# Int8 cross-attention, mixture of experts, fp8 cross-attention and ternary feed-forward

A Trainium2 kernel in Tile, and a series of changes to it. Each change is traced through the code, then its result is given.

The residual `x` stays in SBUF as `k.x` while four stages run in turn: `xattn_int8`, `moe`, `xattn_fp8` and `ffn_ternary`. TensorE does the products and transposes into PSUM tiles, VectorE and ScalarE evacuate and normalise them, GpSimd does the power and some element-wise steps, and DMAs on the Sync, ScalarE and GpSimd queues move weights and rows. In `moe`, token rows are scattered to expert slots in DRAM, read back by `load_rows`, multiplied by the owner's weights and gathered by `fetch`; its closing part also computes the context keys and values of the next stage. Work is cut into small step functions whose order in the code interleaves independent chains. Tiles share a fixed number of slots per tag, and semaphores derived from each tile's accesses, together with a few manual edges, order the engines.

## The inputs

The reference program's inputs, by name, type and shape:

~~~text
x: float32 [4, 512, 512]
ctx_2048: float32 [4, 512, 512]
g_xattn: float32 [2]
g_ffn: float32 [2]
L0_xattn_wq: float32 [512, 512]
L0_xattn_bq: float32 [512]
L0_xattn_wkv: float32 [1024, 512]
L0_xattn_bkv: float32 [1024]
L0_xattn_wp: float32 [512, 512]
L0_xattn_bp: float32 [512]
L0_ffn_gate_w: float32 [512, 8]
L0_ffn_w1: float32 [8, 512, 448]
L0_ffn_w2: float32 [8, 448, 512]
L0_ffn_w3: float32 [8, 512, 448]
L0_ffn_sw1: float32 [512, 448]
L0_ffn_sw2: float32 [448, 512]
L0_ffn_sw3: float32 [512, 448]
L0_ffn_expert_bias: float32 [8]
L1_xattn_ln_w: float32 [512]
L1_xattn_ln_b: float32 [512]
L1_xattn_wq: float32 [2048, 512]
L1_xattn_wq_scale: float32 []
L1_xattn_q_in_scale: float32 [512]
L1_xattn_wqx: float32 [2048, 512]
L1_xattn_wqx_scale: float32 []
L1_xattn_qx_in_scale: float32 [512]
L1_xattn_wk: float32 [1024, 512]
L1_xattn_wk_scale: float32 []
L1_xattn_k_in_scale: float32 [512]
L1_xattn_wv: float32 [1024, 512]
L1_xattn_wv_scale: float32 []
L1_xattn_v_in_scale: float32 [512]
L1_xattn_w_kv_x: float32 [2048, 512]
L1_xattn_qln_w: float32 [128]
L1_xattn_qln_b: float32 [128]
L1_xattn_kln_w: float32 [128]
L1_xattn_kln_b: float32 [128]
L1_xattn_qxln_w: float32 [128]
L1_xattn_qxln_b: float32 [128]
L1_xattn_kxln_w: float32 [128]
L1_xattn_kxln_b: float32 [128]
L1_xattn_wproj: float32 [512, 4096]
L1_xattn_proj_w_scale: float32 []
L1_xattn_proj_in_scale: float32 []
L1_xattn_proj_smooth: float32 [4096]
L1_ffn_w_gate_up: float32 [2816, 512]
L1_ffn_w_down: float32 [512, 1408]
L1_ffn_norm_weight: float32 [512]
~~~

## The kernel

This version passes the check below. Parts that the changes do not touch are left out, as marked.

~~~python
import math
from contextlib import ExitStack
from functools import partial
import concourse.bass as bass
import concourse.tile as tile
from concourse import mybir
from concourse.bass import ts
from concourse.masks import make_identity
from concourse._compat import with_exitstack
F32 = mybir.dt.float32
BF = mybir.dt.bfloat16
F32R = mybir.dt.float32r
U16 = mybir.dt.uint16
I32 = mybir.dt.int32
AF = mybir.ActivationFunctionType
ALU = mybir.AluOpType
AX = mybir.AxisListType
PSUM = bass.MemoryType.PSUM
P = 128
B, S, D = 4, 512, 512
T = B * S
NT = T // P
TB = S // P
KC = D // P
EPS = 1e-5
MAGIC = 12582912.0
BIG = 3.0e38
H0, DH0 = 16, 32
E, HID, HC = 8, 448, 112
NHC = HID // HC
SLOTS = (2 * T + E * (P - 1)) // P
G, HPG, D1 = 8, 2, 128
FP8_MAX = 448.0
NP = G // 2
HP = 2 * HPG
F, FCH = 1408, 352
NF = F // P
_COLS = [
# ... lines 39 to 43 left out
_ROWS = [
# ... lines 45 to 47 left out
def _offsets(parts):
    out, at = {}, 0
    for name, n in parts:
        out[name] = (at, at + n)
        at += n
    return out, at
COLS, NCOLS = _offsets(_COLS)
ROWS, NROWS = _offsets(_ROWS)
class Kernel:
    def __init__(self, ctx, tc, a, out):
# ... lines 58 to 60 left out
        const = ctx.enter_context(tc.tile_pool(name="const", bufs=1))
        self.const = const
        self.small = ctx.enter_context(tc.tile_pool(name="small", bufs=4))
        self.x = const.tile([P, NT, D], F32, name="x_res")
        xv = a["x"].rearrange("(n p) d -> p n d", p=P)
        self.pcol = const.tile([P, NCOLS], F32, name="pcol_sb")
        self.rows = const.tile([P, NROWS], F32, name="rows_sb")
# ... lines 68 to 71 left out
        self.ident = const.tile([P, P], F32, name="ident")
        make_identity(nc, self.ident)
        self.identb = const.tile([P, P], BF, name="identb")
        nc.vector.tensor_copy(self.identb, self.ident)
        self.ones = const.tile([P, P], F32, name="ones")
        nc.gpsimd.memset(self.ones, 1.0)
        self.neghalf = const.tile([P, 8], F32, name="neghalf")
        nc.gpsimd.memset(self.neghalf, -0.5)
        self.tg = const.tile([P, 4], F32, name="tg")
        nc.scalar.activation(self.tg, self.row("gates"), AF.Tanh)
    def col(self, name):
        lo, hi = COLS[name]
        return self.pcol[:, lo:hi]
    def row(self, name):
        lo, hi = ROWS[name]
        return self.rows[:, lo:hi]
    def spread(self, pool, name):
        v = pool.tile([P, D], F32, name=f"{name}_sb")
        self.nc.sync.dma_start(v, self.a[name].partition_broadcast(P))
        return v
    def evac(self, out, in_):
        self.flip ^= 1
        if self.flip:
            self.nc.vector.tensor_copy(out, in_)
        else:
            self.nc.scalar.copy(out, in_)
    def rsqrt_eps(self, out, var, n):
        nc = self.nc
        ve = self.small.tile([P, n], F32, tag="ve")
        nc.vector.tensor_scalar(ve, var, EPS, None, ALU.add)
        nc.gpsimd.tensor_tensor(out, ve, self.neghalf[:, :n], ALU.pow)
    def layernorm(self, pairs):
        nc, n = self.nc, len(pairs)
        mv = self.small.tile([P, n, 2], F32, tag="ln_mv")
        for i, (_, src) in enumerate(pairs):
            st = self.small.tile([P, 6], F32, tag="ln_st")
            nc.vector.bn_stats(st, src)
            nc.vector.bn_aggr(mv[:, i, :], st)
        rstd = self.small.tile([P, n], F32, tag="ln_rstd")
# ... lines 111 to 115 left out
    def int8_scales(self, s, r, amax):
        nc = self.nc
        nc.vector.tensor_scalar(s, amax, 1.0 / 127.0, 1e-8, ALU.mult, ALU.max)
        nc.vector.reciprocal(r, s)
    def absmax(self, out, src):
        self.nc.vector.tensor_reduce(out, src, AX.X, ALU.max, apply_absolute_value=True)
    def round_codes(self, out, src, r, tmp):
        nc = self.nc
        nc.vector.tensor_scalar(tmp, src, r, MAGIC, ALU.mult, ALU.add)
        nc.vector.tensor_scalar(out, tmp, -MAGIC, None, ALU.add)
    def round_e4m3(self, out, y, e, c, t):
        nc = self.nc
        nc.vector.tensor_scalar(e, y.bitcast(U16), 0x7F80, None, ALU.bitwise_and)
        nc.vector.tensor_scalar(c, e.bitcast(BF), 2.0**-6, 1.5 * 2.0**20, ALU.max, ALU.mult)
        nc.gpsimd.tensor_tensor(t, y, c, ALU.add)
        nc.gpsimd.tensor_tensor(out, t, c, ALU.subtract)
    def normalised(self, hn, ps, heads, sq, ws=None, ws2=None):
        nc = self.nc
        nc.scalar.activation(sq, ps, AF.Square)
        ss = self.small.tile([P, heads], F32, tag="g_ss")
        nc.vector.tensor_reduce(ss, sq, AX.X, ALU.add)
        nc.vector.tensor_scalar(ss, ss, ws2 or 1.0 / D1, EPS, ALU.mult, ALU.add)
        rstd = self.small.tile([P, heads], F32, tag="g_rstd")
        nc.gpsimd.tensor_tensor(rstd, ss, self.neghalf[:, :heads], ALU.pow)
        if ws is not None:
            nc.vector.tensor_scalar(rstd, rstd, ws, None, ALU.mult)
        nc.vector.tensor_tensor(
            hn, ps, rstd[:, :, None].to_broadcast([P, heads, D1]), ALU.mult
        )
    def row_of(self, ps, vec):
        nc = self.nc
        diag = self.small.tile([P, P], F32, tag="diag")
        nc.gpsimd.tensor_scalar(diag, self.ident, vec, 1.0, ALU.mult, ALU.mult)
        nc.tensor.matmul(ps, lhsT=self.ones, rhs=diag, start=True, stop=True)
class Codes:
    def __init__(self, k, pool):
        nc = k.nc
        self.k, self.pool = k, pool
        lo, hi = COLS["q_in"][0], COLS["smooth"][1]
        self.rin = pool.tile([P, hi - lo], F32, name="r_in")
        nc.vector.reciprocal(self.rin, k.pcol[:, lo:hi])
    def place(self, i, dtype, name):
        return self.pool.tile([P, KC, S], dtype, tag=f"g_xq{i}", name=name)
    def tokens(self, b, new_xn, new_tmp, new_ps, pool):
        k, nc = self.k, self.k.nc
        xq = [self.place(i, F32R, f"g_xq{i}_{b}") for i in range(4)]
        got = {}
        def norm():
            xn = new_xn(b)
            k.layernorm([(xn[:, t, :], k.x[:, b * TB + t, :]) for t in range(TB)])
            k.layernorm([(xn[:, t, :], xn[:, t, :]) for t in range(TB)])
            got["xn"] = xn
        def codes(c):
            xn = got["xn"]
            pt = new_ps()
            for t in range(TB):
                nc.tensor.transpose(pt[:, ts(t, P)], xn[:, t, ts(c, P)], k.ident)
            lnT = new_tmp()
            nc.vector.tensor_scalar(
                lnT, pt, k.col("ln_w")[:, c : c + 1], k.col("ln_b")[:, c : c + 1],
                ALU.mult, ALU.add,
            )
            for i in range(4):
                j = i * KC + c
                fp8_codes(k, pool, new_tmp(), xq[i][:, c, :], lnT, self.rin[:, j : j + 1])
        return xq, [norm] + [partial(codes, c) for c in range(KC)]
class Line:
    def __init__(self):
        self.now, self.due, self.steps, self.every = 0, {}, [], 1
    def later(self, ticks, step):
        self.due.setdefault(self.now + ticks, []).append(step)
    def fill(self, steps, every):
        self.steps, self.every = list(steps), every
    def tick(self):
        for step in self.due.pop(self.now, []):
            step()
        if self.steps and self.now % self.every == 0:
            self.steps.pop(0)()
        self.now += 1
    def fill_all(self):
        while self.steps:
            self.steps.pop(0)()
    def drain(self):
        while self.due:
            self.tick()
def xattn_int8(k):
    nc, tc, a = k.nc, k.tc, k.a
    HG = KC
    with ExitStack() as ctx:
        wpool = ctx.enter_context(tc.tile_pool(name="a_w", bufs=1))
        p1 = ctx.enter_context(tc.tile_pool(name="a_1", bufs=1))
        p2 = ctx.enter_context(tc.tile_pool(name="a_2", bufs=2))
        p4 = ctx.enter_context(tc.tile_pool(name="a_4", bufs=4))
        p5 = ctx.enter_context(tc.tile_pool(name="a_5", bufs=5))
        p6 = ctx.enter_context(tc.tile_pool(name="a_6", bufs=6))
        dram = ctx.enter_context(
            tc.tile_pool(name="a_d", bufs=2, space=bass.MemoryType.DRAM)
        )
        ps_m = ctx.enter_context(tc.tile_pool(name="a_psm", bufs=2, space=PSUM))
        ps_s = ctx.enter_context(tc.tile_pool(name="a_pss", bufs=2, space=PSUM))
        ps_t = ctx.enter_context(tc.tile_pool(name="a_pst", bufs=2, space=PSUM))
        ps_o = ctx.enter_context(tc.tile_pool(name="a_pso", bufs=2, space=PSUM))
# ... lines 218 to 220 left out
        wkvT = wpool.tile([P, KC, 2 * D], F32, name="wkvT")
        nc.sync.dma_start(wkvT, a["wkvT"].rearrange("(c p) o -> p c o", p=P))
        ctxTs = {}
        def load_ctx(b):
            ctxTs[b] = p1.tile([P, KC, S], F32, tag="a_ctxT", name=f"a_ctxT{b}")
            nc.sync.dma_start(
                ctxTs[b], a["ctxT"][:, ts(b, S)].rearrange("(c p) t -> p c t", p=P)
            )
        load_ctx(0)
        zero = wpool.tile([P, D], F32, name="zero")
# ... lines 231 to 236 left out
        def coded_weight(name):
            am = k.small.tile([P, KC], F32, tag="w_am")
            ws = []
            for oc in range(KC):
                w = p6.tile([P, D], F32, tag="a_tmp", name=f"raw_{name}{oc}")
# ... lines 242 to 244 left out
            s = wpool.tile([P, KC], F32, name=f"s_{name}")
            r = k.small.tile([P, KC], F32, tag="w_r")
            k.int8_scales(s, r, am)
            codes = p1.tile([P, KC, D], BF, tag="a_xc", name=f"codes_{name}")
            for oc, w in enumerate(ws):
                k.round_codes(codes[:, oc, :], w, r[:, oc : oc + 1], w)
            wT = wpool.tile([P, KC, D], BF, name=f"T_{name}")
            for ic in range(KC):
                pt = ps_m.tile([P, D], BF, tag="ps_m", name=f"ptw_{name}{ic}")
# ... lines 254 to 259 left out
        bq = wpool.tile([P, KC], F32, name="bq_scaled")
        nc.vector.tensor_scalar(bq, k.col("bq"), scale, None, ALU.mult)
        wpT, sp = coded_weight("wp")
        pb = ps_m.tile([P, D], F32, tag="ps_m", name="sp_rows")
        for oc in range(KC):
            k.row_of(pb[:, ts(oc, P)], sp[:, oc : oc + 1])
        sp_row = wpool.tile([P, D], F32, name="sp_row")
        k.evac(sp_row, pb)
        def stacked(name, src, bias, order):
            hl = p2.tile([P, 2, S], F32R, tag="a_hl", name=f"hl_{name}")
# ... lines 270 to 273 left out
            by_half = dram.tile([P, 2, S], F32, tag="a_dhl", name=f"dhl_{name}")
            nc.sync.dma_start(by_half, hl.bitcast(F32))
            made = p2.tile([P, 4, S], F32R, tag=f"a_{name[0]}4", name=f"st_{name}")
# ... lines 277 to 282 left out
        def prepare(b):
            ctxT = ctxTs.pop(b)
            v = p2.tile([P, TB, D], F32, tag="a_v", name=f"a_v{b}")
            xc = p1.tile([P, TB, D], BF, tag="a_xc", name=f"a_xc{b}")
            xcT = p1.tile([P, KC, S], BF, tag="a_xcT", name=f"a_xcT{b}")
            sx = k.small.tile([P, TB], F32, tag="x_s", name=f"a_sx{b}")
            sx_row = p1.tile([P, S], F32, tag="a_sxrow", name=f"a_sxrow{b}")
            def codes():
                xns = [
                    p6.tile([P, D], F32, tag="a_tmp", name=f"a_xn{b}_{t}") for t in range(TB)
                ]
                k.layernorm([(xn, k.x[:, b * TB + t, :]) for t, xn in enumerate(xns)])
                am = k.small.tile([P, TB], F32, tag="x_am")
                for t, xn in enumerate(xns):
                    k.absmax(am[:, t : t + 1], xn)
                rx = k.small.tile([P, TB], F32, tag="x_r")
# ... lines 299 to 301 left out
            def value(t):
                pv = ps_m.tile([P, D], F32, tag="ps_m")
                for ic in range(KC):
                    nc.tensor.matmul(
                        pv, lhsT=ctxT[:, ic, ts(t, P)], rhs=wkvT[:, ic, D : 2 * D],
                        start=(ic == 0), stop=(ic == KC - 1),
                    )
                nc.vector.tensor_tensor(v[:, t, :], pv, bv, ALU.add)
            def turn(ic):
                pt = ps_m.tile([P, S], BF, tag="ps_m")
                for t in range(TB):
                    nc.tensor.transpose(pt[:, ts(t, P)], xc[:, t, ts(ic, P)], k.identb)
                k.evac(xcT[:, ic, :], pt)
            def scales():
                pb = ps_m.tile([P, S], F32, tag="ps_m")
                for t in range(TB):
                    k.row_of(pb[:, ts(t, P)], sx[:, t : t + 1])
                k.evac(sx_row, pb)
# ... lines 320 to 323 left out
        def heads(b, oc, of):
            ctxT, _, xcT, sx_row = of
            got = {}
            def key():
                pk = ps_m.tile([P, S], F32, tag="ps_m")
                for ic in range(KC):
                    nc.tensor.matmul(
                        pk, lhsT=wkvT[:, ic, ts(oc, P)], rhs=ctxT[:, ic, :],
                        start=(ic == 0), stop=(ic == KC - 1),
                    )
                got["k"] = stacked(
                    f"k{b}_{oc}", pk, k.col("bk")[:, oc : oc + 1], (0, 1, 0, 1)
                )
            def query():
                pq = ps_m.tile([P, S], F32, tag="ps_m")
# ... lines 339 to 343 left out
                qs = p6.tile([P, S], F32, tag="a_tmp")
# ... lines 345 to 349 left out
        def attend(line, b, oc, qk, of, batch):
            v = of[1]
            if oc == 0:
                batch["sums"] = p2.tile([P, TB, H0], F32, tag="a_sums", name=f"a_sums{b}")
            sums = batch["sums"]
            oT = p5.tile([P, S], F32, tag="a_oT", name=f"a_oT{b}_{oc}")
            batch["oT", oc] = oT
            got = {}
            def scores(h, qt):
                pss = ps_s.tile([P, S], F32, tag="ps_s")
# ... lines 360 to 363 left out
                nm = k.small.tile([P, 1], F32, tag="nm")
                nc.vector.tensor_reduce(nm, pss, AX.X, ALU.max, negate=True)
                p = p4.tile([P, S], F32, tag="a_p")
# ... lines 367 to 371 left out
            def turn(h, qt):
                half = qt // 2
                if qt % 2 == 0:
                    got["pT", h, half] = p6.tile(
                        [P, TB, 2 * P], F32, tag="a_pT", name=f"a_pT{b}_{oc}_{h}_{half}"
                    )
                p = got.pop(("p", h, qt))
                pt = ps_t.tile([P, TB, P], F32, tag="ps_t")
                for c in range(TB):
                    nc.tensor.transpose(pt[:, c, :], p[:, ts(c, P)], k.ident)
                k.evac(got["pT", h, half][:, :, ts(qt % 2, P)], pt)
            def weigh(half):
                pTs = [got.pop(("pT", h, half)) for h in range(4)]
                po = ps_o.tile([P, 2 * P], F32, tag="ps_o")
                for c in range(TB):
                    for h in range(4):
                        nc.tensor.matmul(
                            po[ts(h, DH0)], lhsT=v[:, c, ts(oc * 4 + h, DH0)],
                            rhs=pTs[h][:, c, :], start=(c == 0), stop=(c == TB - 1),
                        )
                k.evac(oT[:, ts(half, 2 * P)], po)
            def codes(qt):
                pt = ps_m.tile([P, D], F32, tag="ps_m")
                for c in range(KC):
                    nc.tensor.transpose(pt[:, ts(c, P)], batch["oT", c][:, ts(qt, P)], k.ident)
                rs = k.small.tile([P, H0], F32, tag="a_rs")
                nc.vector.reciprocal(rs, sums[:, qt, :])
                o = p6.tile([P, D], F32, tag="a_tmp")
# ... lines 400 to 405 left out
                am = k.small.tile([P, 1], F32, tag="o_am")
                k.absmax(am, o)
                so = k.small.tile([P, 1], F32, tag="o_s")
                ro = k.small.tile([P, 1], F32, tag="o_r")
                k.int8_scales(so, ro, am)
                c8 = p2.tile([P, D], BF, tag="a_oc")
                k.round_codes(c8, o, ro, o)
                got["c8", qt] = c8, so
            def project(qt):
                c8, so = got.pop(("c8", qt))
                pt = ps_m.tile([P, D], BF, tag="ps_m")
                for c in range(KC):
                    nc.tensor.transpose(pt[:, ts(c, P)], c8[:, ts(c, P)], k.identb)
                c8T = p2.tile([P, D], BF, tag="a_ocT")
                k.evac(c8T, pt)
                pp = ps_m.tile([P, D], F32, tag="ps_m")
# ... lines 422 to 426 left out
                y = p6.tile([P, D], F32, tag="a_tmp")
# ... lines 428 to 447 left out
        for b in range(B):
            batch = {}
            for oc in range(HG):
                now, now_of = qk, of
                if oc + 1 < HG:
                    qk, steps = heads(b, oc + 1, of)
                elif b + 1 < B:
                    load_ctx(b + 1)
                    of, steps = prepare(b + 1)
                    qk, more = heads(b + 1, 0, of)
                    steps = steps + more
                else:
                    steps = []
                line.fill(steps, 1)
# ... lines 462 to 464 left out
def moe(k, split, codes8, scratch):
    nc, tc, a = k.nc, k.tc, k.a
    with ExitStack() as ctx:
        p1 = ctx.enter_context(tc.tile_pool(name="m_1", bufs=1))
        p2 = ctx.enter_context(tc.tile_pool(name="m_2", bufs=2))
        p4 = ctx.enter_context(tc.tile_pool(name="m_4", bufs=5))
        p6 = ctx.enter_context(tc.tile_pool(name="m_6", bufs=6))
        ps = ctx.enter_context(tc.tile_pool(name="m_s", bufs=2))
        ps_m = ctx.enter_context(tc.tile_pool(name="m_psm", bufs=2, space=PSUM))
        ps_h = ctx.enter_context(tc.tile_pool(name="m_psh", bufs=4, space=PSUM))
        ps_o = ctx.enter_context(tc.tile_pool(name="m_pso", bufs=2, space=PSUM))
        rows_in = k.slots
        rows_out = tc.dram_tile([SLOTS * P, D], F32, name="slots_out")
        w13 = [p1.tile([P, KC, 2, HID], F32, name=f"m_w13_{j}") for j in range(2)]
        w2 = [p1.tile([HC, NHC, D], F32, name=f"m_w2_{j}") for j in range(2)]
        def load_shared():
            nc.sync.dma_start(w13[1], a["sw13"])
            nc.sync.dma_start(w2[1], a["sw2"])
        gw = p1.tile([P, KC, E], F32, name="gate_w")
        nc.sync.dma_start(gw, a["gate_w"].rearrange("(c p) e -> p c e", p=P))
        load_shared()
        def iota(shape, name, pattern):
            v = p1.tile(shape, F32, name=name)
            nc.gpsimd.iota(
                v, pattern=pattern, base=0, channel_multiplier=0,
                allow_small_or_imprecise_dtypes=True,
            )
            return v
        iota8 = iota([P, E], "iota8", [[1, E]])
        iota_s = iota([1, SLOTS], "iota_s", [[1, SLOTS]])
        before = p1.tile([P, P], F32, name="before")
# ... lines 496 to 499 left out
        csum = [p1.tile([P, 8 + NT, E], F32, name=f"csum{j}") for j in range(2)]
        esum = [p1.tile([P, 4 + E], F32, name=f"esum{j}") for j in range(2)]
# ... lines 502 to 505 left out
        lg = p1.tile([P, NT, E], F32, name="logits")
        for b in range(B):
            xn.append(p6.tile([P, TB, D], F32, tag="m_big", name=f"m_xn{b}"))
            xT.append(codes8.place(b, F32, f"m_xT{b}"))
        for b in range(B):
            k.layernorm([(xn[b][:, t, :], k.x[:, b * TB + t, :]) for t in range(TB)])
            for c in range(KC):
                pt = ps_m.tile([P, S], F32, tag="ps_m")
                for t in range(TB):
                    nc.tensor.transpose(pt[:, ts(t, P)], xn[b][:, t, ts(c, P)], k.ident)
                k.evac(xT[b][:, c, :], pt)
            pg = ps_m.tile([P, TB, E], F32, tag="ps_m")
# ... lines 518 to 524 left out
        def shared(b):
            h = p6.tile([HC, NHC, S], F32, tag="m_big", name=f"m_h{b}")
            for m in range(NHC):
                pu = ps_h.tile([HC, S], F32, tag="ps_h")
                pw = ps_h.tile([HC, S], F32, tag="ps_h")
                for half, pp in enumerate((pu, pw)):
                    for c in range(KC):
                        nc.tensor.matmul(
                            pp, lhsT=w13[1][:, c, half, ts(m, HC)], rhs=xT[b][:, c, :],
                            start=(c == 0), stop=(c == KC - 1),
                        )
                sl = p4.tile([P, S], F32, tag="m_row", name=f"m_sl{b}_{m}")
                nc.scalar.activation(sl[:HC], pu, AF.Silu)
                nc.vector.tensor_tensor(h[:, m, :], sl[:HC], pw, ALU.mult)
            for t in range(TB):
                po = ps_o.tile([P, D], F32, tag="ps_o")
                for m in range(NHC):
                    nc.tensor.matmul(
                        po, lhsT=h[:, m, ts(t, P)], rhs=w2[1][:, m, :],
                        start=(m == 0), stop=(m == NHC - 1),
                    )
                xt = k.x[:, b * TB + t, :]
                nc.vector.scalar_tensor_tensor(xt, po, k.tg[:, 2:3], xt, ALU.mult, ALU.add)
        def bc(col):
            return col[:, :, None].to_broadcast([P, NT, E])
        def by_expert(name):
            return p1.tile([P, NT, E], F32, name=name)
        def by_token(name):
            return p1.tile([P, NT], F32, name=name)
# ... lines 554 to 583 left out
        pt = ps_m.tile([P, 2, NT, E], F32, tag="ps_m", name="r_counts")
# ... lines 585 to 596 left out
        nt = p1.tile([P, E], F32, name="r_nt")
# ... lines 598 to 612 left out
        ends = p1.tile([1, SLOTS, E], F32, name="r_ends")
# ... lines 614 to 617 left out
        owner = p1.tile([1, SLOTS], F32, name="r_owner")
        nc.vector.tensor_reduce(owner, ends, AX.X, ALU.add)
        owners = p1.tile([1, SLOTS], I32, name="r_owners")
        nc.vector.tensor_scalar(owners, owner, E - 1.0, None, ALU.min)
        where, score = [], []
        for r, hot in enumerate(hots):
# ... lines 624 to 627 left out
            posi = p1.tile([P, NT], I32, name=f"r_posi{r}")
# ... lines 629 to 633 left out
            score.append(s)
        def at_rows(of, r, n):
            return bass.IndirectOffsetOnAxis(ap=where[r][:, n : n + 1], axis=0)
        scatters = []
        for n in range(NT):
            for r in range(2):
                row = p4.tile([P, D], F32, tag="m_row", name=f"m_row{n}_{r}")
# ... lines 641 to 651 left out
        def load(s):
            e = got["e", s] = nc.values_load(
                owners[:, s : s + 1], engines=(mybir.EngineType.SP,), min_val=0, max_val=E - 1,
                skip_runtime_bounds_check_because="it is at most E - 1 by construction",
            )
            got["new", s] = None if s < 2 else e != got["e", s - 2]
            nc.sync.dma_start(w13[s % 2], a["w13"][e], cond=got["new", s])
        def load_rows(s):
            work = p6.tile([P, 4, D], F32, tag="m_big", name=f"m_work{s}")
            rows = nc.scalar.dma_start(work[:, 0, :], rows_in[ts(s, P), :])
            for scatter in scatters:
                tc.add_manual_dep(
                    rows.ins, scatter.name,
                    mybir.DependencyInfo(mybir.DependencyClass.Sync, mybir.DependencyReason.DATA),
                    reason="any of them may write a row of the slot",
                )
            got["work", s] = work
        def load_down(s):
            nc.sync.dma_start(w2[s % 2], a["w2"][got["e", s]], cond=got["new", s])
        def turn_in(s):
            work = got["work", s]
            pt = ps_m.tile([P, KC, P], F32, tag="ps_m")
            for c in range(KC):
                nc.tensor.transpose(pt[:, c, :], work[:, 0, ts(c, P)], k.ident)
            k.evac(work[:, 1, :].rearrange("p (c t) -> p c t", c=KC), pt)
        def up(s):
            work, w = got["work", s], w13[s % 2]
            pu = ps_h.tile([P, HID], F32, tag="ps_h")
            pw = ps_h.tile([P, HID], F32, tag="ps_h")
            for c in range(KC):
                for half, pp in enumerate((pu, pw)):
                    nc.tensor.matmul(
                        pp, lhsT=work[:, 1, ts(c, P)], rhs=w[:, c, half, :],
                        start=(c == 0), stop=(c == KC - 1),
                    )
            nc.scalar.activation(work[:, 2, 0:HID], pu, AF.Silu)
            nc.vector.tensor_tensor(work[:, 2, 0:HID], work[:, 2, 0:HID], pw, ALU.mult)
        def turn_hidden(s):
            work = got["work", s]
            pt = ps_m.tile([P, NHC, P], F32, tag="ps_m")
            for m in range(NHC):
                nc.tensor.transpose(pt[:HC, m, :], work[:, 2, ts(m, HC)], k.ident)
            k.evac(work[:HC, 3, :].rearrange("p (c t) -> p c t", c=NHC), pt[:HC])
        def down(s):
            work, w = got.pop(("work", s)), w2[s % 2]
            po = ps_o.tile([P, D], F32, tag="ps_o")
            for m in range(NHC):
                nc.tensor.matmul(
                    po, lhsT=work[:HC, 3, ts(m, P)], rhs=w[:, m, :],
                    start=(m == 0), stop=(m == NHC - 1),
                )
            y = p4.tile([P, D], F32, tag="m_row", name=f"m_y{s}")
            nc.scalar.activation(y, po, AF.Copy, scale=k.tg[:, 2:3])
            nc.scalar.dma_start(rows_out[ts(s, P), :], y)
# ... lines 706 to 713 left out
        for s in range(SLOTS):
# ... lines 715 to 725 left out
            for _ in range(-(-len(split) // (SLOTS - s))):
                split.pop(0)(ps)
        ctxT = []
        for b in range(B):
            ctxT.append(p6.tile([P, KC, S], F32, tag="m_big", name=f"m_ctxT{b}"))
            nc.sync.dma_start(
                ctxT[b], a["ctxT"][:, ts(b, S)].rearrange("(c p) t -> p c t", p=P)
            )
        kaff = p1.tile([P, 2], F32, name="kx_affine")
        for j, name in enumerate(("kxln_w", "kxln_b")):
            nc.vector.tensor_scalar(
                kaff[:, j : j + 1], k.col(name), 1.0 / math.sqrt(D1), None, ALU.mult
            )
        def fetch(n):
            for r in range(2):
                y = p4.tile([P, D], F32, tag="m_row", name=f"m_got{n}_{r}")
                nc.gpsimd.indirect_dma_start(y, None, rows_out, at_rows(where, r, n))
                xt = k.x[:, n, :]
                nc.vector.tensor_tensor(xt, xt, y, ALU.add)
        def context(i):
            w = p6.tile([P, KC, 512], F32, tag="m_big", name=f"m_wx{i}")
            nc.sync.dma_start(w, a["w_kvx"][i])
            for c in range(KC):
                centred(k, w[:, c, 0:256], 2)
            for b in range(B):
                for t in range(TB):
                    pk = ps_h.tile([P, 2 * 2, D1], F32, tag="ps_h")
                    for c in range(KC):
                        nc.tensor.matmul(
                            pk, lhsT=ctxT[b][:, c, ts(t, P)], rhs=w[:, c, :],
                            start=(c == 0), stop=(c == KC - 1),
                        )
                    hn = p4.tile([P, 2, 2, D1], F32, tag="m_row", name=f"m_hn{i}_{b}_{t}")
                    k.normalised(hn[:, 0], pk[:, 0:2, :], 2, hn[:, 1])
                    kv = p4.tile([P, 2, 2, D1], F32, tag="m_row", name=f"m_kv{i}_{b}_{t}")
                    nc.scalar.copy(kv[:, 1], pk[:, 2:4, :])
                    pt = ps_m.tile([P, 2, P], F32, tag="ps_m")
                    for h in range(2):
                        nc.tensor.transpose(pt[:, h, :], hn[:, 0, h, :], k.ident)
                    nc.vector.tensor_scalar(
                        kv[:, 0], pt, kaff[:, 0:1], kaff[:, 1:2], ALU.mult, ALU.add
                    )
                    nc.sync.dma_start(scratch["kx"][b, i, t], kv)
                yield
        def new_xn(b):
            return p6.tile([P, TB, D], F32, tag="m_big", name=f"g_xn{b}")
        def new_tmp():
            return p4.tile([P, S], F32, tag="m_row", name="m_tmp")
        def new_ps():
            return ps_m.tile([P, S], F32, tag="ps_m", name="m_ps")
        for n in range(TB):
            fetch(n)
        first, steps = codes8.tokens(0, new_xn, new_tmp, new_ps, p2)
        rest = list(range(TB, NT))
        n = 0
        for i in range(NP):
            for _ in context(i):
                n += 1
                if n >= 3 and steps:
                    steps.pop(0)()
                elif rest:
                    for _ in range(2):
                        if rest:
                            fetch(rest.pop(0))
        return first
def centred(k, w, heads):
    nc = k.nc
    wv = w.rearrange("p (h d) -> p h d", d=D1)
    m = k.small.tile([P, heads], F32, tag="s_mean")
    nc.vector.tensor_reduce(m, wv, AX.X, ALU.add)
    nc.vector.tensor_scalar(m, m, -1.0 / D1, None, ALU.mult)
    nc.vector.tensor_tensor(wv, wv, m[:, :, None].to_broadcast([P, heads, D1]), ALU.add)
def split_weights(k):
    nc, tc, a = k.nc, k.tc, k.a
    s = {
        "q": tc.dram_tile([NP, P, KC, 2, 512], F32, name="s_q"),
        "qx": tc.dram_tile([NP, P, KC, 2, 512], F32, name="s_qx"),
        "kv": tc.dram_tile([NP, P, KC, 2, 512], F32, name="s_kv"),
        "kx": tc.dram_tile([B, NP, TB, P, 2, 2, D1], F32, name="s_kx"),
        "proj": tc.dram_tile([NP, 2, HP, P, 2, 512], F32, name="s_proj"),
    }
    def scaled(out, raw, name, c):
        nc.vector.tensor_scalar(out, raw, k.col(name)[:, c : c + 1], None, ALU.mult)
    def halves(pool, raw, to):
        hl = pool.tile([P, 2, 512], F32R, tag="s_hl")
        nc.scalar.copy(hl[:, 0, :], raw)
        nc.gpsimd.tensor_tensor(hl[:, 1, :], raw, hl[:, 0, :].bitcast(F32), ALU.subtract)
        nc.sync.dma_start(to, hl.bitcast(F32))
    def fetch(pool, of):
        raw = pool.tile([P, 512], F32, tag="s_raw")
        nc.sync.dma_start(raw, of)
        return raw
    def query(name, i, c, pool):
        raw = fetch(pool, a[f"w_{name}"][i, :, c, :])
        scaled(raw, raw, f"{name}_in", c)
        centred(k, raw, HP)
        halves(pool, raw, s[name][i, :, c])
    def key_value(i, c, pool):
        raw = fetch(pool, a["w_kv"][i, :, c, :])
        scaled(raw[:, 0:256], raw[:, 0:256], "k_in", c)
        scaled(raw[:, 256:512], raw[:, 256:512], "v_in", c)
        centred(k, raw[:, 0:256], 2)
        halves(pool, raw, s["kv"][i, :, c])
    def project(i, src, h, pool):
        halves(pool, fetch(pool, a["w_proj"][i, src, h]), s["proj"][i, src, h])
# ... lines 831 to 837 left out
def xattn_fp8(k, scratch, codes8, sources):
    nc, tc, a = k.nc, k.tc, k.a
    with ExitStack() as ctx:
        p1 = ctx.enter_context(tc.tile_pool(name="g_1", bufs=1))
        p2 = ctx.enter_context(tc.tile_pool(name="g_2", bufs=2))
        p3 = ctx.enter_context(tc.tile_pool(name="g_3", bufs=3))
        p4 = ctx.enter_context(tc.tile_pool(name="g_4", bufs=4))
        p5 = ctx.enter_context(tc.tile_pool(name="g_5", bufs=5))
        p6 = ctx.enter_context(tc.tile_pool(name="g_6", bufs=6))
        ps_p = ctx.enter_context(tc.tile_pool(name="g_psp", bufs=2, space=PSUM))
        ps_s = ctx.enter_context(tc.tile_pool(name="g_pss", bufs=2, space=PSUM))
        ps_t = ctx.enter_context(tc.tile_pool(name="g_pst", bufs=2, space=PSUM))
        ps_o = ctx.enter_context(tc.tile_pool(name="g_pso", bufs=2, space=PSUM))
# ... lines 851 to 853 left out
        for name in ("wq_s", "wqx_s", "wk_s"):
            ws[name] = k.row(name)
            ws2[name] = p1.tile([P, 1], F32, name=f"{name}2")
            nc.vector.tensor_tensor(ws2[name], ws[name], ws[name], ALU.mult)
            nc.vector.tensor_scalar(ws2[name], ws2[name], 1.0 / D1, None, ALU.mult)
        gain = p1.tile([P, 1], F32, name="out_gain")
        nc.vector.tensor_tensor(gain, k.row("pin_s"), k.row("pw_s"), ALU.mult)
        nc.vector.tensor_tensor(gain, gain, k.tg[:, 1:2], ALU.mult)
        kaff = p1.tile([P, 2], F32, name="k_affine")
        for i, name in enumerate(("kln_w", "kln_b")):
            nc.vector.tensor_scalar(kaff[:, i : i + 1], k.col(name), scale, None, ALU.mult)
        def new_xn(b):
            return p3.tile([P, TB, D], F32, tag="g_pT", name=f"g_xn{b}")
        def new_tmp():
            return p5.tile([P, S], F32, tag="g_tmp", name="g_tmp")
        def new_ps():
            return ps_p.tile([P, S], F32, tag="ps_p", name="g_ps")
        def tokens(b):
            return codes8.tokens(b, new_xn, new_tmp, new_ps, p2)
        def load_w(source, i, tag):
            made = []
            for c in range(KC):
                w = p6.tile([P, 2, 512], F32R, tag="g_w", name=f"g_w{source}{tag}_{c}")
                nc.sync.dma_start(w.bitcast(F32), scratch[source][i, :, c])
                made.append(w)
            return made
        def normalised(ps, heads, w_scale, hn):
            sq = p5.tile([P, heads, D1], F32, tag="g_tmp")
            k.normalised(hn, ps, heads, sq, ws[w_scale], ws2[w_scale])
        def project_in(b, i, src, sources):
            tag = f"{b}_{i}_{src}"
            qT = p2.tile([P, HP, S], F32, tag="g_qT", name=f"g_qT{tag}")
            kT = p2.tile([P, 2, S], F32, tag="g_kT", name=f"g_kT{tag}")
            v = p2.tile([P, TB, 2 * D1], F32, tag="g_v", name=f"g_v{tag}")
            got = {}
            def multiply_q(t):
                if t == 0:
                    got["q"] = load_w("qx" if src else "q", i, tag)
                pq = ps_p.tile([P, HP, D1], F32, tag="ps_p")
# ... lines 893 to 899 left out
                hn = p5.tile([P, HP, D1], F32, tag="g_tmp")
                normalised(pq, HP, "wqx_s" if src else "wq_s", hn)
                got["hq", t] = hn
            def turn_q(t):
                hn = got.pop(("hq", t))
                pt = ps_t.tile([P, HP, P], F32, tag="ps_t")
                for h in range(HP):
                    nc.tensor.transpose(pt[:, h, :], hn[:, h, :], k.ident)
                n = "qxln" if src else "qln"
                nc.scalar.activation(
                    qT[:, :, ts(t, P)], pt, AF.Identity,
                    scale=k.col(f"{n}_w"), bias=k.col(f"{n}_b"),
                )
            def multiply_kv(t):
                pk = ps_p.tile([P, 2 * 2, D1], F32, tag="ps_p")
                if t == 0:
                    got["kv"] = load_w("kv", i, tag)
                for half, of in ((0, 2), (1, 3)):
                    for c in range(KC):
                        for part in range(2):
                            nc.tensor.matmul(
                                pk[:, ts(half, 2), :], lhsT=sources[of][:, c, ts(t, P)],
                                rhs=got["kv"][c][:, part, ts(half, 256)],
                                start=(c == 0 and part == 0),
                                stop=(c == KC - 1 and part == 1),
                            )
                hn = p5.tile([P, 2, D1], F32, tag="g_tmp")
                normalised(pk[:, 0:2, :], 2, "wk_s", hn)
                got["hk", t] = hn
                vt = v[:, t, :].rearrange("p (h d) -> p h d", d=D1)
                nc.scalar.activation(vt, pk[:, 2:4, :], AF.Copy, scale=k.row("wv_s"))
            def turn_k(t):
                hn = got.pop(("hk", t))
                pt = ps_t.tile([P, 2, P], F32, tag="ps_t")
                for h in range(2):
                    nc.tensor.transpose(pt[:, h, :], hn[:, h, :], k.ident)
                nc.vector.tensor_scalar(
                    kT[:, :, ts(t, P)], pt, kaff[:, 0:1], kaff[:, 1:2], ALU.mult, ALU.add
                )
            steps = [partial(f, t) for t in range(TB) for f in (multiply_q, turn_q)]
            if src:
                kv = scratch["kx"][b, i]
                for h in range(2):
                    nc.sync.dma_start(
                        kT[:, h, :].rearrange("p (t s) -> p t s", t=TB),
                        kv[:, :, 0, h].rearrange("t p s -> p t s"),
                    )
                nc.sync.dma_start(
                    v, kv[:, :, 1].rearrange("t p h d -> p t (h d)")
                )
            else:
                steps += [partial(f, t) for t in range(TB) for f in (multiply_kv, turn_k)]
            return (qT, kT, v), steps
        def attend(line, b, i, src, qkv):
            qT, kT, v = qkv
            got, codes = {}, []
            wp = []
            for h in range(HP):
                w = p4.tile([P, 2, 512], F32R, tag="g_wp", name=f"g_wp{b}_{i}_{src}_{h}")
                nc.sync.dma_start(w.bitcast(F32), scratch["proj"][i, src, h])
                wp.append(w)
            def scores(n, h, qt):
                pss = ps_s.tile([P, S], F32, tag="ps_s")
                nc.tensor.matmul(
                    pss, lhsT=qT[:, h, ts(qt, P)], rhs=kT[:, h // HPG, :], start=True, stop=True
                )
                nm = k.small.tile([P, 1], F32, tag="nm")
                nc.vector.tensor_reduce(nm, pss, AX.X, ALU.max, negate=True)
                p = p3.tile([P, S], F32, tag="g_p")
                sm = k.small.tile([P, 1], F32, tag="g_sm")
                nc.scalar.activation(p, pss, AF.Exp, bias=nm, accum_out=sm)
                rs = k.small.tile([P, 1], F32, tag="g_rs")
# ... lines 972 to 974 left out
            def turn(n, h, qt):
                if qt == 0:
                    got["pT"] = p3.tile([P, TB, S], F32, tag="g_pT", name=f"g_pT{b}_{i}_{src}_{h}")
                p = got.pop(n)
                pt = ps_t.tile([P, TB, P], F32, tag="ps_t")
                for c in range(TB):
                    nc.tensor.transpose(pt[:, c, :], p[:, ts(c, P)], k.ident)
                k.evac(got["pT"][:, :, ts(qt, P)], pt)
                if qt == TB - 1:
                    got["full", h] = got.pop("pT")
            def weigh(h):
                pT = got.pop(("full", h))
                po = ps_o.tile([P, S], F32, tag="ps_o")
# ... lines 988 to 992 left out
                cq = p5.tile([P, S], F32R, tag="g_cq", name=f"g_cq{b}_{i}_{src}{h}")
# ... lines 994 to 996 left out
            def project_out(t):
                po = ps_o.tile([P, D], F32, tag="ps_o")
# ... lines 999 to 1033 left out
def fp8_codes(k, pool, t, out, src, r):
    nc = k.nc
    y = pool.tile([P, S], BF, tag="f_y")
    nc.vector.tensor_scalar(y, src, r, FP8_MAX, ALU.mult, ALU.min)
    nc.vector.tensor_scalar(y, y, -FP8_MAX, None, ALU.max)
    e = pool.tile([P, S], U16, tag="f_e")
    c = pool.tile([P, S], BF, tag="f_c")
    k.round_e4m3(out, y, e, c, t)
def ffn_ternary(k):
    nc, tc, a = k.nc, k.tc, k.a
    out = k.out.rearrange("(n p) d -> p n d", p=P)
    with ExitStack() as ctx:
        p1 = ctx.enter_context(tc.tile_pool(name="f_1", bufs=1))
        p2 = ctx.enter_context(tc.tile_pool(name="f_2", bufs=2))
        ps_t = ctx.enter_context(tc.tile_pool(name="f_pst", bufs=2, space=PSUM))
        ps_g = ctx.enter_context(tc.tile_pool(name="f_psg", bufs=4, space=PSUM))
        ps_o = ctx.enter_context(tc.tile_pool(name="f_pso", bufs=2, space=PSUM))
        norm_w = k.spread(p1, "norm_w")
        def ternary(name, n, cols):
            codes = p1.tile([P, n, cols], BF, name=f"codes_{name}")
            inv = p1.tile([P, 1], F32, name=f"inv_{name}")
            part = p1.tile([P, n], F32, name=f"part_{name}")
            raws = []
            for i in range(n):
                w = p1.tile([P, cols], F32, tag=f"raw_{name}{i}", name=f"raw_{name}{i}")
# ... lines 1059 to 1063 left out
            tot = p1.tile([P, 1], F32, name=f"tot_{name}")
            nc.vector.tensor_reduce(tot, part, AX.X, ALU.add)
            pm = ps_o.tile([P, 1], F32, tag="ps_o")
            nc.tensor.matmul(pm, lhsT=k.ones, rhs=tot, start=True, stop=True)
            mean = p1.tile([P, 1], F32, name=f"mean_{name}")
# ... lines 1069 to 1071 left out
            sc = p1.tile([P, 1], F32, name=f"sc_{name}")
# ... lines 1073 to 1081 left out
        inv_dg = p1.tile([P, 1], F32, name="inv_dg")
        nc.vector.tensor_tensor(inv_dg, inv_d, k.tg[:, 3:4], ALU.mult)
        def token_codes(codes, src, tmp, gain, tag):
            am = k.small.tile([P, 1], F32, tag=f"{tag}_am")
            k.absmax(am, src)
            r = k.small.tile([P, 1], F32, tag=f"{tag}_r")
# ... lines 1088 to 1090 left out
            dq = k.small.tile([P, 1], F32, tag=f"{tag}_dq")
# ... lines 1092 to 1095 left out
        def enter(n):
            xt = k.x[:, n, :]
            xn = p2.tile([P, D], F32, tag="t_xn")
            k.layernorm([(xn, xt)])
            sqr = p2.tile([P, D], F32, tag="t_sq")
            ms = k.small.tile([P, 1], F32, tag="t_ms")
            nc.scalar.activation(sqr, xn, AF.Square, accum_out=ms)
            nc.vector.tensor_scalar(ms, ms, 1.0 / D, None, ALU.mult)
            rr = k.small.tile([P, 1], F32, tag="t_rr")
            k.rsqrt_eps(rr, ms, 1)
            nc.vector.scalar_tensor_tensor(xn, xn, rr, norm_w, ALU.mult, ALU.mult)
            xc = p2.tile([P, D], BF, tag="t_xc")
            dq = token_codes(xc, xn, sqr, inv_g, "tx")
            pt = ps_t.tile([P, D], BF, tag="ps_t")
            for c in range(KC):
                nc.tensor.transpose(pt[:, ts(c, P)], xc[:, ts(c, P)], k.identb)
            xcT = p2.tile([P, D], BF, tag="t_xcT")
            k.evac(xcT, pt)
            return xcT, dq
        def widen(xcT, dq):
            hid = p2.tile([P, F], F32, tag="t_hid")
            for j in range(F // FCH):
                pg = ps_g.tile([P, FCH], F32, tag="ps_g")
                pu = ps_g.tile([P, FCH], F32, tag="ps_g")
# ... lines 1120 to 1125 left out
                gt = p2.tile([P, FCH], F32, tag="t_gt")
                nc.scalar.activation(gt, pg, AF.Relu, scale=dq)
                ut = p2.tile([P, FCH], F32, tag="t_ut")
                nc.vector.scalar_tensor_tensor(ut, pu, dq, gt, ALU.mult, ALU.mult)
                nc.gpsimd.tensor_tensor(hid[:, ts(j, FCH)], ut, gt, ALU.mult)
            tmp = p2.tile([P, F], F32, tag="t_tmp")
            hc = p2.tile([P, F], BF, tag="t_hc")
            dq2 = token_codes(hc, hid, tmp, inv_dg, "th")
            return hc, dq2
        def leave(n, hc, dq2):
            xt = k.x[:, n, :]
            hcT = p2.tile([P, NF, P], BF, tag="t_hcT")
            for f0, f1 in ((0, 8), (8, NF)):
                pt = ps_t.tile([P, f1 - f0, P], BF, tag="ps_t")
# ... lines 1140 to 1142 left out
            po = ps_o.tile([P, D], F32, tag="ps_o")
# ... lines 1144 to 1148 left out
            y = p2.tile([P, D], F32, tag="t_y")
# ... lines 1150 to 1161 left out
def kernel_body(ctx: ExitStack, tc: tile.TileContext, a: dict, out: bass.AP):
    k = Kernel(ctx, tc, a, out)
    xattn_int8(k)
    scratch, split = split_weights(k)
    with tc.tile_pool(name="codes", bufs=1) as pool:
        codes8 = Codes(k, pool)
        first = moe(k, split, codes8, scratch)
        xattn_fp8(k, scratch, codes8, first)
    ffn_ternary(k)
# ... lines 1171 to 1174 left out
    def cols(v, n):
        return v.reshape(n, P).T
# ... lines 1177 to 1195 left out
    def lin(w):
        return w.reshape(NP, -1, KC, P).transpose(0, 3, 2, 1)
    def up(w1, w3):
        w = np.stack([w1, w3], axis=-2)
        return np.moveaxis(w.reshape(*w.shape[:-3], KC, P, 2, HID), -4, -3)
    def down(w):
        return np.moveaxis(w.reshape(*w.shape[:-2], NHC, HC, D), -3, -2)
# ... lines 1203 to 1224 left out
def kernel(**inputs):
# ... lines 1226 to 1230 left out
    for name, v in arrays.items():
        t = nc.dram_tensor(name, v.shape, mybir.dt.from_np(v.dtype), kind="ExternalInput")
        a[name[3:-5]] = t.ap()
    out = nc.dram_tensor("out_0_dram", (T, D), F32, kind="ExternalOutput").ap()
# ... lines 1235 to 1239 left out
~~~

## The check

Each version is built for the chip and then run in the instruction-level simulator with its race detector on. The run must end, and the outputs must be finite and agree with the reference within bounds. A version can fail by a data race (a PSUM bank conflict among them), a semaphore race, a deadlock, NaN or inf, wrong values, a read of memory that it has not written, or a refusal by the build. The simulator fills memory that was never written with NaN and refuses most reads of bytes that still belong to an earlier tile. Tile gives a tile its slot at its first write; tiles of one tag take their slots in the order in which the code first writes them, while other ready work may be reordered; a deadlock over slots is found when the kernel is built.

## Change 1, to the kernel above

~~~diff
--- before.py
+++ after.py
@@ -198,6 +198,14 @@
     def drain(self):
         while self.due:
             self.tick()
+def staggered(pairs):
+    steps, last = [], None
+    for first, second in pairs:
+        steps.append(first)
+        if last:
+            steps.append(last)
+        last = second
+    return steps + [last]
 def xattn_int8(k):
     nc, tc, a = k.nc, k.tc, k.a
     HG = KC
@@ -936,7 +944,7 @@
                 nc.vector.tensor_scalar(
                     kT[:, :, ts(t, P)], pt, kaff[:, 0:1], kaff[:, 1:2], ALU.mult, ALU.add
                 )
-            steps = [partial(f, t) for t in range(TB) for f in (multiply_q, turn_q)]
+            pairs = [(partial(multiply_q, t), partial(turn_q, t)) for t in range(TB)]
             if src:
                 kv = scratch["kx"][b, i]
                 for h in range(2):
@@ -948,8 +956,8 @@
                     v, kv[:, :, 1].rearrange("t p h d -> p t (h d)")
                 )
             else:
-                steps += [partial(f, t) for t in range(TB) for f in (multiply_kv, turn_k)]
-            return (qT, kT, v), steps
+                pairs += [(partial(multiply_kv, t), partial(turn_k, t)) for t in range(TB)]
+            return (qT, kT, v), staggered(pairs)
         def attend(line, b, i, src, qkv):
             qT, kT, v = qkv
             got, codes = {}, []
~~~

The change adds `staggered`, with which `project_in` of `xattn_fp8` places each `turn_q` or `turn_k` after the next multiply step instead of directly after its own. Two things are to be checked: whether the five `g_tmp` slots cover an `hn` kept across the following multiply, and whether every part of `qT` and `kT` is still written before `attend` reads it.

In `multiply_q` the `g_tmp` tile `hn` goes to `k.normalised`, which first writes `sq`, also of tag `g_tmp`, reads it in its `tensor_reduce`, and only then writes `hn`. `staggered` yields multiply 0, multiply 1, turn 0, multiply 2, turn 1 and so on. While one `hn` waits, the next multiply writes one `sq` and one `hn`; then the turn reads the waiting `hn` for the last time. Two `hn` and one `sq` are three tiles against `bufs=5`. A `codes` step of `tokens` takes `g_tmp` tiles too, but it needs `lnT` and one temporary at a time, and with two waiting `hn` that is four. The keys `("hq", t)` and `("hk", t)` differ for each t, so no kept tile is overwritten in `got`.

Each pass appends `first` and, from the second pass on, the kept `last`; `return steps + [last]` adds the final turn. Four pairs give 8 steps for `src` and eight pairs give 16 otherwise, as many as the earlier lists, and the final step is still `turn_q` or `turn_k` at t = 3. `tick` and `fill_all` empty a list of equal length at the same points, so every column block of `qT` and `kT` is written before `scores` reads it.

Verdict: it passes the check.

Result: the version passed the check.

## Change 2, to the kernel above

~~~diff
--- before.py
+++ after.py
@@ -467,7 +467,7 @@
     with ExitStack() as ctx:
         p1 = ctx.enter_context(tc.tile_pool(name="m_1", bufs=1))
         p2 = ctx.enter_context(tc.tile_pool(name="m_2", bufs=2))
-        p4 = ctx.enter_context(tc.tile_pool(name="m_4", bufs=5))
+        p4 = ctx.enter_context(tc.tile_pool(name="m_4", bufs=7))
         p6 = ctx.enter_context(tc.tile_pool(name="m_6", bufs=6))
         ps = ctx.enter_context(tc.tile_pool(name="m_s", bufs=2))
         ps_m = ctx.enter_context(tc.tile_pool(name="m_psm", bufs=2, space=PSUM))
~~~

The change raises `bufs` of the `m_4` pool in `moe` from 5 to 7, so the tag `m_row` has two more slots. Two things are to be checked: whether the larger pool fits in SBUF beside the other open pools, and whether the ScalarE queue keeps an order in which no `load_rows` DMA waits on scatters that need a later `Silu` of `shared`.

An `m_row` tile is `[P, D]` in F32, 2 KiB per partition, so seven take 14 KiB. Beside them stand `x_res` with 32 KiB, the four `g_xq` tiles with 32, `w13` with 28, `w2` with 16, `f_y`, `f_e` and `f_c` twice with 6, six `m_big` with 48, and `s_hl` and `s_raw` twice with 12. That is 188 KiB. The Trainium skill's SBUF page gives about 208 KiB usable, and the other printed tiles are small: four `diag` buffers make 2 KiB, two `csum` 1.5 KiB, `r_ends` 1.2 KiB. The pool fits.

Every `rows` DMA carries a `Sync` edge from each entry of `scatters`, so it enters the ScalarE queue after all of them. Slots of `m_row` go out in code order, so a `row` tile can wait only for an `m_row` tile written earlier in the code. If that is an `sl`, its `Silu` was placed before the scatter, hence before the DMA. A later `sl` never holds back an earlier `row`, and seven slots only make waits rarer.

Verdict: it passes the check.

Result: the version passed the check.

## Change 3, on top of change 1

~~~diff
--- before.py
+++ after.py
@@ -475,7 +475,7 @@
     with ExitStack() as ctx:
         p1 = ctx.enter_context(tc.tile_pool(name="m_1", bufs=1))
         p2 = ctx.enter_context(tc.tile_pool(name="m_2", bufs=2))
-        p4 = ctx.enter_context(tc.tile_pool(name="m_4", bufs=5))
+        p4 = ctx.enter_context(tc.tile_pool(name="m_4", bufs=7))
         p6 = ctx.enter_context(tc.tile_pool(name="m_6", bufs=6))
         ps = ctx.enter_context(tc.tile_pool(name="m_s", bufs=2))
         ps_m = ctx.enter_context(tc.tile_pool(name="m_psm", bufs=2, space=PSUM))
@@ -530,6 +530,7 @@
                         start=(c == 0), stop=(c == KC - 1),
                     )
             k.evac(lg[:, ts(b, TB), :], pg)
+        silus = []
         def shared(b):
             h = p6.tile([HC, NHC, S], F32, tag="m_big", name=f"m_h{b}")
             for m in range(NHC):
@@ -542,7 +543,7 @@
                             start=(c == 0), stop=(c == KC - 1),
                         )
                 sl = p4.tile([P, S], F32, tag="m_row", name=f"m_sl{b}_{m}")
-                nc.scalar.activation(sl[:HC], pu, AF.Silu)
+                silus.append(nc.scalar.activation(sl[:HC], pu, AF.Silu).ins)
                 nc.vector.tensor_tensor(h[:, m, :], sl[:HC], pw, ALU.mult)
             for t in range(TB):
                 po = ps_o.tile([P, D], F32, tag="ps_o")
@@ -673,6 +674,13 @@
                     mybir.DependencyInfo(mybir.DependencyClass.Sync, mybir.DependencyReason.DATA),
                     reason="any of them may write a row of the slot",
                 )
+            tc.add_manual_dep(
+                rows.ins, silus[B * NHC - NHC - 1].name,
+                mybir.DependencyInfo(
+                    mybir.DependencyClass.NoSync, mybir.DependencyReason.SCHED_ONLY
+                ),
+                reason="order of ScalarE's queue",
+            )
             got["work", s] = work
         def load_down(s):
             nc.sync.dma_start(w2[s % 2], a["w2"][got["e", s]], cond=got["new", s])
@@ -750,31 +758,36 @@
                 nc.gpsimd.indirect_dma_start(y, None, rows_out, at_rows(where, r, n))
                 xt = k.x[:, n, :]
                 nc.vector.tensor_tensor(xt, xt, y, ALU.add)
-        def context(i):
+        def context_weights(i):
             w = p6.tile([P, KC, 512], F32, tag="m_big", name=f"m_wx{i}")
             nc.sync.dma_start(w, a["w_kvx"][i])
             for c in range(KC):
                 centred(k, w[:, c, 0:256], 2)
-            for b in range(B):
-                for t in range(TB):
-                    pk = ps_h.tile([P, 2 * 2, D1], F32, tag="ps_h")
-                    for c in range(KC):
-                        nc.tensor.matmul(
-                            pk, lhsT=ctxT[b][:, c, ts(t, P)], rhs=w[:, c, :],
-                            start=(c == 0), stop=(c == KC - 1),
-                        )
-                    hn = p4.tile([P, 2, 2, D1], F32, tag="m_row", name=f"m_hn{i}_{b}_{t}")
-                    k.normalised(hn[:, 0], pk[:, 0:2, :], 2, hn[:, 1])
-                    kv = p4.tile([P, 2, 2, D1], F32, tag="m_row", name=f"m_kv{i}_{b}_{t}")
-                    nc.scalar.copy(kv[:, 1], pk[:, 2:4, :])
-                    pt = ps_m.tile([P, 2, P], F32, tag="ps_m")
-                    for h in range(2):
-                        nc.tensor.transpose(pt[:, h, :], hn[:, 0, h, :], k.ident)
-                    nc.vector.tensor_scalar(
-                        kv[:, 0], pt, kaff[:, 0:1], kaff[:, 1:2], ALU.mult, ALU.add
+            return w
+        def context(i, b, t, w):
+            got = []
+            def multiply():
+                pk = ps_h.tile([P, 2 * 2, D1], F32, tag="ps_h")
+                for c in range(KC):
+                    nc.tensor.matmul(
+                        pk, lhsT=ctxT[b][:, c, ts(t, P)], rhs=w[:, c, :],
+                        start=(c == 0), stop=(c == KC - 1),
                     )
-                    nc.sync.dma_start(scratch["kx"][b, i, t], kv)
-                yield
+                hn = p4.tile([P, 2, 2, D1], F32, tag="m_row", name=f"m_hn{i}_{b}_{t}")
+                k.normalised(hn[:, 0], pk[:, 0:2, :], 2, hn[:, 1])
+                kv = p4.tile([P, 2, 2, D1], F32, tag="m_row", name=f"m_kv{i}_{b}_{t}")
+                nc.scalar.copy(kv[:, 1], pk[:, 2:4, :])
+                got.extend((hn, kv))
+            def turn():
+                hn, kv = got
+                pt = ps_m.tile([P, 2, P], F32, tag="ps_m")
+                for h in range(2):
+                    nc.tensor.transpose(pt[:, h, :], hn[:, 0, h, :], k.ident)
+                nc.vector.tensor_scalar(
+                    kv[:, 0], pt, kaff[:, 0:1], kaff[:, 1:2], ALU.mult, ALU.add
+                )
+                nc.sync.dma_start(scratch["kx"][b, i, t], kv)
+            return multiply, turn
         def new_xn(b):
             return p6.tile([P, TB, D], F32, tag="m_big", name=f"g_xn{b}")
         def new_tmp():
@@ -785,16 +798,22 @@
             fetch(n)
         first, steps = codes8.tokens(0, new_xn, new_tmp, new_ps, p2)
         rest = list(range(TB, NT))
-        n = 0
+        w = context_weights(0)
+        pairs = []
         for i in range(NP):
-            for _ in context(i):
-                n += 1
-                if n >= 3 and steps:
+            for b in range(B):
+                pairs += [context(i, b, t, w) for t in range(TB)]
+            if i + 1 < NP:
+                w = context_weights(i + 1)
+        for n, step in enumerate(staggered(pairs)):
+            step()
+            if n % 8 == 7:
+                if n >= 3 * 8 and steps:
                     steps.pop(0)()
-                elif rest:
-                    for _ in range(2):
-                        if rest:
-                            fetch(rest.pop(0))
+                for _ in range(2 if n < 3 * 8 else 1):
+                    if rest:
+                        fetch(rest.pop(0))
+        assert not steps and not rest
         return first
 def centred(k, w, heads):
     nc = k.nc
~~~

The change gives `m_row` seven slots, orders the `load_rows` DMAs after a `Silu` of `shared`, and splits `context` into staggered multiply and turn steps with weights requested separately. Two things are to be checked: whether `silus[B * NHC - NHC - 1]` exists and can precede every `rows` DMA, and whether `g_xn0` gets an `m_big` slot without needing `m_row` tiles written after those of `codes`.

Each call of `shared` appends `NHC` = 4 entries, so `silus[B * NHC - NHC - 1]` is index 11, the last `Silu` of the third call. It reads `pu`, made from `w13[1]` and `xT[b]`, which no `rows` DMA writes. The edge closes no circle.

All four `context_weights` calls run before any step, the first ahead of the loop that builds `pairs` and three in it. First writes of `m_big` are therefore `m_ctxT0` to `m_ctxT3`, `m_wx0` to `m_wx3`, then `g_xn0`. Of six slots the contexts keep four. `m_wx2` follows `m_wx0` after multiplies 0 to 15; `m_wx3` needs `m_wx1` freed by multiplies 16 to 31; `g_xn0` stands behind `m_wx3`.

From k = 1 on, multiply k runs at n = 2k - 1, so `norm` comes after multiply 16 (n = 31) and the first `codes` after multiply 20 (n = 39). Its `lnT` needs `g_xn0`. The `hn` of multiply 21 is a later `m_row` tile and waits behind `lnT`. Unread, the `pk` tiles of multiplies 21 to 24 fill four `ps_h` slots, and multiply 25 cannot start. `m_wx1` stays held, so `m_wx3`, `g_xn0` and `lnT` never come.

Verdict: it deadlocks.

Result: the version deadlocked.

~~~text
DeadlockException: Deadlock detected!
Tile m_wx3_8776 (needed by I-8777, InstDMACopy from kernel.py::763) is waiting for a slot of tag 'm_big' of pool 'm_6' (bufs=6); all of that tag's slots are held by m_ctxT0_8667, m_ctxT1_8669, m_ctxT2_8671, m_ctxT3_8673, m_wx1_8740, m_wx2_8758.
Tile pk_9516 (needed by I-9517, InstMatmult from kernel.py::772) is waiting for a slot of tag 'ps_h' of pool 'm_psh' (bufs=4); all of that tag's slots are held by pk_9379, pk_9399, pk_9419, pk_9439.
If the tiles on a line above must be live at the same time, raise bufs= for their tag or give some of them another tag.
  line 1262, in kernel: with tile.TileContext(nc) as tc:
~~~

## Change 4, on top of change 1

~~~diff
--- before.py
+++ after.py
@@ -475,8 +475,8 @@
     with ExitStack() as ctx:
         p1 = ctx.enter_context(tc.tile_pool(name="m_1", bufs=1))
         p2 = ctx.enter_context(tc.tile_pool(name="m_2", bufs=2))
-        p4 = ctx.enter_context(tc.tile_pool(name="m_4", bufs=5))
-        p6 = ctx.enter_context(tc.tile_pool(name="m_6", bufs=6))
+        p4 = ctx.enter_context(tc.tile_pool(name="m_4", bufs=4))
+        p6 = ctx.enter_context(tc.tile_pool(name="m_6", bufs=7))
         ps = ctx.enter_context(tc.tile_pool(name="m_s", bufs=2))
         ps_m = ctx.enter_context(tc.tile_pool(name="m_psm", bufs=2, space=PSUM))
         ps_h = ctx.enter_context(tc.tile_pool(name="m_psh", bufs=4, space=PSUM))
@@ -530,6 +530,7 @@
                         start=(c == 0), stop=(c == KC - 1),
                     )
             k.evac(lg[:, ts(b, TB), :], pg)
+        silus = []
         def shared(b):
             h = p6.tile([HC, NHC, S], F32, tag="m_big", name=f"m_h{b}")
             for m in range(NHC):
@@ -542,7 +543,7 @@
                             start=(c == 0), stop=(c == KC - 1),
                         )
                 sl = p4.tile([P, S], F32, tag="m_row", name=f"m_sl{b}_{m}")
-                nc.scalar.activation(sl[:HC], pu, AF.Silu)
+                silus.append(nc.scalar.activation(sl[:HC], pu, AF.Silu).ins)
                 nc.vector.tensor_tensor(h[:, m, :], sl[:HC], pw, ALU.mult)
             for t in range(TB):
                 po = ps_o.tile([P, D], F32, tag="ps_o")
@@ -673,6 +674,13 @@
                     mybir.DependencyInfo(mybir.DependencyClass.Sync, mybir.DependencyReason.DATA),
                     reason="any of them may write a row of the slot",
                 )
+            tc.add_manual_dep(
+                rows.ins, silus[B * NHC - NHC - 1].name,
+                mybir.DependencyInfo(
+                    mybir.DependencyClass.NoSync, mybir.DependencyReason.SCHED_ONLY
+                ),
+                reason="order of ScalarE's queue",
+            )
             got["work", s] = work
         def load_down(s):
             nc.sync.dma_start(w2[s % 2], a["w2"][got["e", s]], cond=got["new", s])
@@ -750,31 +758,36 @@
                 nc.gpsimd.indirect_dma_start(y, None, rows_out, at_rows(where, r, n))
                 xt = k.x[:, n, :]
                 nc.vector.tensor_tensor(xt, xt, y, ALU.add)
-        def context(i):
+        def context_weights(i):
             w = p6.tile([P, KC, 512], F32, tag="m_big", name=f"m_wx{i}")
             nc.sync.dma_start(w, a["w_kvx"][i])
             for c in range(KC):
                 centred(k, w[:, c, 0:256], 2)
-            for b in range(B):
-                for t in range(TB):
-                    pk = ps_h.tile([P, 2 * 2, D1], F32, tag="ps_h")
-                    for c in range(KC):
-                        nc.tensor.matmul(
-                            pk, lhsT=ctxT[b][:, c, ts(t, P)], rhs=w[:, c, :],
-                            start=(c == 0), stop=(c == KC - 1),
-                        )
-                    hn = p4.tile([P, 2, 2, D1], F32, tag="m_row", name=f"m_hn{i}_{b}_{t}")
-                    k.normalised(hn[:, 0], pk[:, 0:2, :], 2, hn[:, 1])
-                    kv = p4.tile([P, 2, 2, D1], F32, tag="m_row", name=f"m_kv{i}_{b}_{t}")
-                    nc.scalar.copy(kv[:, 1], pk[:, 2:4, :])
-                    pt = ps_m.tile([P, 2, P], F32, tag="ps_m")
-                    for h in range(2):
-                        nc.tensor.transpose(pt[:, h, :], hn[:, 0, h, :], k.ident)
-                    nc.vector.tensor_scalar(
-                        kv[:, 0], pt, kaff[:, 0:1], kaff[:, 1:2], ALU.mult, ALU.add
+            return w
+        def context(i, b, t, w):
+            got = []
+            def multiply():
+                pk = ps_h.tile([P, 2 * 2, D1], F32, tag="ps_h")
+                for c in range(KC):
+                    nc.tensor.matmul(
+                        pk, lhsT=ctxT[b][:, c, ts(t, P)], rhs=w[:, c, :],
+                        start=(c == 0), stop=(c == KC - 1),
                     )
-                    nc.sync.dma_start(scratch["kx"][b, i, t], kv)
-                yield
+                hn = p4.tile([P, 2, 2, D1], F32, tag="m_row", name=f"m_hn{i}_{b}_{t}")
+                k.normalised(hn[:, 0], pk[:, 0:2, :], 2, hn[:, 1])
+                kv = p4.tile([P, 2, 2, D1], F32, tag="m_row", name=f"m_kv{i}_{b}_{t}")
+                nc.scalar.copy(kv[:, 1], pk[:, 2:4, :])
+                got.extend((hn, kv))
+            def turn():
+                hn, kv = got
+                pt = ps_m.tile([P, 2, P], F32, tag="ps_m")
+                for h in range(2):
+                    nc.tensor.transpose(pt[:, h, :], hn[:, 0, h, :], k.ident)
+                nc.vector.tensor_scalar(
+                    kv[:, 0], pt, kaff[:, 0:1], kaff[:, 1:2], ALU.mult, ALU.add
+                )
+                nc.sync.dma_start(scratch["kx"][b, i, t], kv)
+            return multiply, turn
         def new_xn(b):
             return p6.tile([P, TB, D], F32, tag="m_big", name=f"g_xn{b}")
         def new_tmp():
@@ -785,16 +798,22 @@
             fetch(n)
         first, steps = codes8.tokens(0, new_xn, new_tmp, new_ps, p2)
         rest = list(range(TB, NT))
-        n = 0
+        w = context_weights(0)
+        pairs = []
         for i in range(NP):
-            for _ in context(i):
-                n += 1
-                if n >= 3 and steps:
+            for b in range(B):
+                pairs += [context(i, b, t, w) for t in range(TB)]
+            if i + 1 < NP:
+                w = context_weights(i + 1)
+        for n, step in enumerate(staggered(pairs)):
+            step()
+            if n % 8 == 7:
+                if n >= 3 * 8 and steps:
                     steps.pop(0)()
-                elif rest:
-                    for _ in range(2):
-                        if rest:
-                            fetch(rest.pop(0))
+                for _ in range(2 if n < 3 * 8 else 1):
+                    if rest:
+                        fetch(rest.pop(0))
+        assert not steps and not rest
         return first
 def centred(k, w, heads):
     nc = k.nc
~~~

The change sets `m_row` to four slots and `m_big` to seven, adds a `Silu`-to-`rows` ordering edge, and splits `context` into staggered steps with weights requested separately. Two things are to be checked: whether `g_xn0` gets an `m_big` slot without needing `m_row` tiles written after those of `codes`, and whether four `m_row` slots serve two `hn`/`kv` pairs plus `fetch` and `codes`.

`context_weights` is called for all four i before any step, once ahead of the loop that builds `pairs` and three times in it, so `m_big` tiles are first written as `m_ctxT0` to `m_ctxT3`, `m_wx0` to `m_wx3`, then `g_xn0`. Seven slots take the contexts and three weights. `m_wx3` follows `m_wx0` after multiplies 0 to 15. `g_xn0` then needs `m_wx1` freed, which takes multiplies 16 to 31.

Two `hn`/`kv` pairs fill the four `m_row` slots whenever n % 8 == 7, the last step apart. A turn writes no new `m_row` tile and frees two slots, enough for a `fetch` row, or for `lnT` and one temporary. The count is no obstacle; the order of the tag is.

From k = 1 on, multiply k runs at n = 2k - 1, so the first `codes` is traced at n = 39, after multiply 20. Its `lnT` needs transposes of `g_xn0`. The `hn` of multiply 21 comes later in `m_row` order and waits for `lnT`. With no `hn`, the `pk` tiles of multiplies 21 to 24 keep all four `ps_h` slots and multiply 25 cannot start. `m_wx1` stays held, `g_xn0` gets no slot, and `lnT` is never written.

Verdict: it deadlocks.

Result: the version deadlocked.

~~~text
DeadlockException: Deadlock detected!
Tile g_xn0_9184 (needed by I-9202, InstTensorScalarPtr from kernel.py::113) is waiting for a slot of tag 'm_big' of pool 'm_6' (bufs=7); all of that tag's slots are held by m_ctxT0_8667, m_ctxT1_8669, m_ctxT2_8671, m_ctxT3_8673, m_wx1_8740, m_wx2_8758, m_wx3_8776.
Tile pk_9516 (needed by I-9517, InstMatmult from kernel.py::772) is waiting for a slot of tag 'ps_h' of pool 'm_psh' (bufs=4); all of that tag's slots are held by pk_9379, pk_9399, pk_9419, pk_9439.
If the tiles on a line above must be live at the same time, raise bufs= for their tag or give some of them another tag.
  line 1262, in kernel: with tile.TileContext(nc) as tc:
~~~
